# A change to a kernel

A Trainium2 kernel in raw Bass. Each change is traced through the code before it is run; then its result is given, and at the end why.

## The inputs

From the reference program:

~~~python
kernel_name = 'mk_flamingo_gated_d4_seqx_r4_b9c0dd'
~~~

The reference program's inputs, by name, type and shape:

~~~text
x: float32 [4, 1024, 256]
ctx_768: float32 [4, 77, 192]
mask_BxS2_bk0: bool [4, 77]
g_xattn: float32 [4]
g_ffn: float32 [4]
L0_xattn_ln_x_g: float32 [192]
L0_xattn_ln_x_b: float32 [192]
L0_xattn_ln_l_g: float32 [256]
L0_xattn_ln_l_b: float32 [256]
L0_xattn_qn_g: float32 [64]
L0_xattn_kn_g: float32 [64]
L0_xattn_Wq: float32 [256, 256]
L0_xattn_Wkv: float32 [512, 192]
L0_xattn_Wlkv: float32 [512, 256]
L0_xattn_Wo: float32 [256, 256]
L0_xattn_bo: float32 [256]
L0_ffn_router_w: float32 [256, 8]
L0_ffn_router_b: float32 [8]
L0_ffn_expert_w: float32 [8, 256, 256]
L0_ffn_expert_b: float32 [8, 256]
L1_xattn_Wq: float32 [256, 256]
L1_xattn_bq: float32 [256]
L1_xattn_Wk: float32 [192, 256]
L1_xattn_bk: float32 [256]
L1_xattn_Wv: float32 [192, 256]
L1_xattn_bv: float32 [256]
L1_xattn_Wo: float32 [256, 256]
L1_xattn_bo: float32 [256]
L1_ffn_gate_w: float32 [256, 8]
L1_ffn_w1: float32 [8, 256, 128]
L1_ffn_w2: float32 [8, 128, 256]
L1_ffn_w3: float32 [8, 256, 128]
L2_xattn_Wq: float32 [256, 1024]
L2_xattn_Wkv: float32 [192, 2048]
L2_xattn_Wproj: float32 [1024, 256]
L2_xattn_bproj: float32 [256]
L2_ffn_kernel: float32 [256, 256]
L2_ffn_bias: float32 [256]
L2_ffn_a: float32 [256, 16]
L2_ffn_b: float32 [16, 256]
L3_xattn_Wq: float32 [256, 256]
L3_xattn_bq: float32 [256]
L3_xattn_Wk: float32 [192, 256]
L3_xattn_bk: float32 [256]
L3_xattn_Wv: float32 [192, 256]
L3_xattn_bv: float32 [256]
L3_xattn_W1: float32 [256, 512]
L3_xattn_b1: float32 [512]
L3_xattn_W2: float32 [512, 256]
L3_xattn_b2: float32 [256]
L3_ffn_router_w: float32 [8, 256]
L3_ffn_w1: float32 [8, 256, 1024]
L3_ffn_b1: float32 [8, 1024]
L3_ffn_w2: float32 [8, 1024, 256]
L3_ffn_b2: float32 [8, 256]
~~~

## The kernel

This version passes the check below. Parts that the changes do not touch are left out, as marked.

~~~python
from contextlib import ExitStack, contextmanager
import concourse.bass as bass
from concourse import mybir
F32 = mybir.dt.float32
F32R = mybir.dt.float32r
BF16 = mybir.dt.bfloat16
U8 = mybir.dt.uint8
U32 = mybir.dt.uint32
ALU = mybir.AluOpType
ACT = mybir.ActivationFunctionType
AX = mybir.AxisListType
P = 128
B, S, D = 4, 1024, 256
T = S // P
DK = D // P
BLK = 512
NB = S // BLK
TB = BLK // P
M = 77
C = 192
C1 = C - P
E = 8
H0, DH0 = 4, 64
H1, DH1 = 16, 16
H2, DH2 = 16, 64
# ... lines 26 to 37 left out
COLS, at = {}, 0
# ... lines 39 to 45 left out
def flamingo_kernel(nc, a, out, upto=8):
    ctx = ExitStack()
    with ctx:
        named = []
        def sb(name, shape, dt=F32, stack=ctx):
            named.append(name)
            name = name if stack is ctx else f"{name}_{len(named)}"
            return stack.enter_context(nc.sbuf_tensor(name, shape, dt))
# ... lines 54 to 56 left out
        def bank(i, n=512):
            return psum[:, 512 * i:512 * i + n]
# ... lines 59 to 65 left out
        def stage(name, count):
            turn[0] ^= 1
            old = sem_banks[1 - turn[0]]
            named.append(name)
            with nc.Block(f"{name}_{len(named)}") as block:
                @block.sync
                def _(sp):
                    sp.sem_clear(range(old[0].num, old[-1].num + 1))
                yield block, sem_banks[turn[0]][:count]
# ... lines 75 to 106 left out
        def wsb(name, shape):
            return arena.enter_context(nc.sbuf_tensor(name, shape, F32))
        w0_qkv = wsb("w0_qkv", [P, DK, 3 * D])
        w0_ckv = wsb("w0_ckv", [P, 2, 2 * D])
        w0_o = wsb("w0_o", [P, DK, D])
        r0 = wsb("r0", [P, DK, E])
        e0_b = wsb("e0_b", [E, D])
        moe_w = wsb("moe_w", [P, DK, E * D])
        w1_q = wsb("w1_q", [P, DK, D])
        w1_k = wsb("w1_k", [P, 2, D])
        w1_v = wsb("w1_v", [P, 2, D])
        w1_o = wsb("w1_o", [P, DK, D])
# ... lines 119 to 125 stand in the diff
        lora_b = wsb("lora_b", [16, D])
        w3_q = wsb("w3_q", [P, DK, D])
        w3_k = wsb("w3_k", [P, 2, D])
        w3_v = wsb("w3_v", [P, 2, D])
        w3_1 = wsb("w3_1", [P, DK, 2 * D])
        w3_2 = wsb("w3_2", [P, 2 * DK, D])
        r3 = wsb("r3", [P, DK, E])
        def col(name, k=0):
            return cols[:, COLS[name] + k:COLS[name] + k + 1]
        def row(name):
            return rows[:, ROWS[name] * D:(ROWS[name] + 1) * D]
        def load(eng, group, *pairs):
            loads[group] = (sem("load_" + group), 16 * len(pairs))
            for dst, src in pairs:
                eng.dma_start(dst, src).then_inc(loads[group][0], 16)
        def loaded(eng, group):
            eng.wait_ge(*loads[group])
        def chunked(dst, src):
            n = src.shape[0]
            if n % P == 0:
                return [(dst[:, :, :], src.rearrange("(k p) n -> p k n", p=P))]
            return [(dst[:, 0, :], src[0:P, :]), (dst[0:n - P, 1, :], src[P:n, :])]
        def tiles_of(c):
            return range(c * TB, (c + 1) * TB)
        def tok(t):
            return slice(t * P, (t + 1) * P)
        def blk(c):
            return slice(c * BLK, (c + 1) * BLK)
# ... lines 154 to 160 left out
        def reload(sp, arrived, pairs):
            for dst, src in pairs:
                sp.dma_start(dst, src).then_inc(arrived, 16)
            sp.wait_ge(arrived, 16 * len(pairs))
        CONTEXT_SEMS = 10
        class Context:
            def __init__(self, sems, stack, base):
                (self.cs, self.ms, self.stated, self.added, self.powed, self.normed, self.masked, self.turned,
                 self.evac, self.rep) = sems
# ... lines 170 to 203 left out
            def vector_repeat(self, dve):
                dve.wait_ge(self.evac, 2)
# ... lines 206 to 210 left out
            def gpsimd(self, pool):
# ... lines 212 to 214 left out
                pool.tensor_tensor(self.rs[:, 1:2], self.rs[:, 0:1], neg_half[0:M, 0:1],
                                   ALU.pow).then_inc(self.powed, 1)
            def tensor(self, pe):
# ... lines 218 to 221 left out
                pe.wait_ge(self.normed, 1)
                pe.transpose(bank(n + 2, M), self.nrm[:, 0:P], ident[0:M, 0:M])
                pe.transpose(bank(n + 3, M)[0:C1, :], self.nrm[:, P:C], ident[0:M, 0:M]).then_inc(self.turned, 1)
            def scalar(self, act):
                n = self.base
                act.wait_ge(self.turned, 1)
                act.activation(ctxT[:, 0, :], bank(n, M), ACT.Copy).then_inc(self.evac, 1)
                act.activation(ctxT[0:C1, 1, :], bank(n + 1, M)[0:C1, :], ACT.Copy).then_inc(self.evac, 1)
                act.wait_ge(self.turned, 2)
                act.activation(cnT[:, 0, :], bank(n + 2, M), ACT.Identity, bias=col("ln_x_b", 0),
                               scale=col("ln_x_g", 0)).then_inc(self.evac, 1)
                act.activation(cnT[0:C1, 1, :], bank(n + 3, M)[0:C1, :], ACT.Identity,
                               bias=col("ln_x_b", 1)[0:C1, :], scale=col("ln_x_g", 1)[0:C1, :]).then_inc(self.evac, 1)
        with stage("prepare", 11 + CONTEXT_SEMS) as (block, (
                zeroed, selected, tanhed, maxed, absmax, scaled, rounded, gates, cleared, xs, measured,
                *sems)):
# ... lines 238 to 240 left out
            context = Context(sems, quant_tmp, 0)
            @block.sync
            def _(sp):
                load(sp, "cols", (cols[:, :], a["cols"]))
                sp.dma_start(x[:, :, :], a["x"][0].rearrange("(t p) d -> p t d", p=P)).then_inc(xs, 16)
                context.sync(sp, 0)
                load(sp, "w0", *chunked(w0_qkv, a["w0_qkv"]), *chunked(w0_ckv, a["w0_ckv"]),
                     *chunked(w0_o, a["w0_o"]))
                load(sp, "rows", (rows[:, :], a["rows"]))
                load(sp, "kern", *chunked(kern, a["L2_ffn_kernel"]))
                load(sp, "e0", *chunked(r0, a["L0_ffn_router_w"]), (e0_b[:, :], a["L0_ffn_expert_b"]),
                     *moe0_weights())
# ... lines 253 to 259 stand in the diff
                     *chunked(w3_v, a["w3_v"]), *chunked(w3_1, a["L3_xattn_W1"]),
                     *chunked(w3_2, a["L3_xattn_W2"]), *chunked(r3, a["r3"]))
                sp.wait_ge(cleared, 1)
                zrows = slots_in.rearrange("(n p r) d -> n p (r d)", p=P, r=T)
                load(sp, "zero", *[(zrows[n].rearrange("p (r z) -> p r z", z=P),
# ... lines 265 to 268 left out
            def _(pe):
                pe.wait_ge(selected, 8)
                context.tensor(pe)
# ... lines 272 to 310 left out
            def _(act):
                loaded(act, "cols")
                act.activation(tg[:, :], cols[:, COLS["gates"]:COLS["gates"] + 8], ACT.Tanh).then_inc(tanhed, 1)
                context.scalar(act)
            @block.vector
            def _(dve):
                dve.memset(zeros[:, :], 0.0).then_inc(cleared, 1)
# ... lines 318 to 338 left out
                dve.tensor_scalar(wq8[:, :, :], wq8[:, :, :], magic, None, ALU.subtract).then_inc(rounded, 1)
                dve.wait_ge(rounded, 2)
                dve.tensor_scalar(wq8[:, :, :], wq8[:, :, :], -8.0, 7.0, ALU.max, ALU.min).then_inc(rounded, 1)
# ... lines 342 to 347 stand in the diff
                self.stated, self.varied, self.added, self.powed, self.normed, self.turned, self.evac = sems
                self.st = sb("st", [P, T, 6], stack=stack)
                self.mv = sb("mv", [P, T, 2], stack=stack)
# ... lines 351 to 363 left out
            def normalise(self, dve, c):
                dve.wait_ge(self.powed, c + 1)
                for t in tiles_of(c):
                    dve.tensor_scalar(xn[:, t, :], x[:, t, :], self.mv[:, t, 0:1], self.rs[:, 1, t:t + 1],
                                      ALU.subtract, ALU.mult).then_inc(self.normed, 1)
            def gpsimd(self, pool):
                for c in range(NB):
# ... lines 371 to 374 left out
                    pool.tensor_tensor(self.rs[:, 1, ts], self.rs[:, 0, ts], neg_half[:, ts],
                                       ALU.pow).then_inc(self.powed, 1)
            def tensor(self, pe):
                for c in range(NB):
                    for t in tiles_of(c):
                        pe.wait_ge(self.normed, t + 1)
# ... lines 381 to 383 left out
            def scalar(self, act):
                for c in range(NB):
                    act.wait_ge(self.turned, DK * TB * (c + 1))
                    for k in range(DK):
                        act.activation(xT[:, k, blk(c)], bank(DK * c + k), ACT.Copy).then_inc(self.evac, 1)
        def add_bias(pool, name, biased):
            for t in range(T):
                pool.tensor_tensor(x[:, t, :], x[:, t, :], row(name), ALU.add).then_inc(biased, 1)
        def first_norm_stage(b):
            with stage("norm0", 8) as (block, (added, powed, scaled, normed, ready, normed_act, turned, evac)), \
                    ExitStack() as tmp:
                rs = sb("rs", [P, 6, T], stack=tmp)
                v0, r, v1, r1, both, offset = (rs[:, i, :] for i in range(6))
                mean, var = mv0[:, :, 0], mv0[:, :, 1]
                @block.gpsimd
                def _(pool):
                    pool.tensor_scalar(v0, var, EPS, None, ALU.add).then_inc(added, 1)
                    pool.wait_ge(added, 1)
                    pool.tensor_tensor(r, v0, neg_half[:, 0:T], ALU.pow).then_inc(powed, 1)
                    pool.wait_ge(scaled, 3)
                    pool.tensor_tensor(r1, v1, neg_half[:, 0:T], ALU.pow).then_inc(powed, 1)
# ... lines 405 to 422 left out
                def _(pe):
                    for t in range(T):
                        pe.wait_ge(normed_act if t % 2 else normed, t // 2 + 1)
                        for k in range(DK):
                            pe.transpose(bank(DK * (t // TB) + k)[:, tok(t % TB)], xn[:, t, tok(k)],
                                         ident[:, :]).then_inc(turned, 1)
                @block.scalar
                def _(act):
                    act.wait_ge(ready, 1)
                    act.wait_ge(sent, b * (16 * T))
                    for t in range(1, T, 2):
                        act.activation(xn[:, t, :], x[:, t, :], ACT.Identity, scale=both[:, t:t + 1],
                                       bias=offset[:, t:t + 1]).then_inc(normed_act, 1)
                    for c in range(NB):
                        act.wait_ge(turned, DK * TB * (c + 1))
                        for k in range(DK):
                            act.activation(xT[:, k, blk(c)], bank(DK * c + k), ACT.Identity,
                                           bias=col("ln_l_b", k), scale=col("ln_l_g", k)).then_inc(evac, 1)
        def project_stage(name, o_tok, w, group, chunks, gate):
            with stage(name, 4 + NORM_SEMS) as (block, (turned, evac, summed, updated, *sems)), \
                    ExitStack() as tmp:
                oT = sb("oT", [P, 2, chunks, P], stack=tmp)
                norm = Norm(sems, tmp)
                per = (chunks + 3) // 4
                @block.tensor
                def _(pe):
                    loaded(pe, group)
                    def turn_tile(t):
                        if t >= 2:
                            pe.wait_ge(evac, per * (t - 1))
# ... lines 453 to 456 left out
                    for t in range(T):
                        if t + 1 < T:
                            turn_tile(t + 1)
                        pe.wait_ge(evac, per * (t + 1))
# ... lines 461 to 465 left out
                        mm.then_inc(summed, 1)
                    norm.tensor(pe)
                @block.scalar
                def _(act):
                    for t in range(T):
                        act.wait_ge(turned, chunks * (t + 1))
                        if t >= 2:
                            act.wait_ge(summed, t - 1)
                        for i in range(per):
                            n = min(4, chunks - 4 * i)
                            act.activation(oT[:, t % 2, 4 * i:4 * i + n, :],
                                           bank(per * (t % 2) + i, n * P).rearrange("p (k q) -> p k q", q=P),
                                           ACT.Copy).then_inc(evac, 1)
                    norm.scalar(act)
                @block.vector
                def _(dve):
                    for t in range(T):
                        dve.wait_ge(summed, t + 1)
                        dve.scalar_tensor_tensor(out=x[:, t, :], in0=bank(6 + t % 2, D), scalar=tg[:, gate:gate + 1],
                                                 in1=x[:, t, :], op0=ALU.mult, op1=ALU.add).then_inc(updated, 1)
                        dve.wait_ge(updated, t + 1)
                        norm.vector(dve, t)
                @block.gpsimd
                def _(pool):
                    norm.gpsimd(pool)
        def halves(h):
            return (slice(64 * (h % 2), 64 * (h % 2) + 64), slice(64 - 64 * (h % 2), 128 - 64 * (h % 2)))
        NPT = 4
        def probs(n):
            return xn[:, 2 * (n % NPT):2 * (n % NPT) + 2, :].rearrange("p t d -> p (t d)")
        NK0 = T + 1
        KEYS0 = S + M
# ... lines 498 to 511 stand in the diff
                @block.tensor
                def _(pe):
                    loaded(pe, "w0")
                    def turn_tile(j):
                        n = key_rows(j)
# ... lines 517 to 522 stand in the diff
                                              ident[0:n, 0:n])
                        mm.then_inc(turned, 1)
                    for j in range(NK0):
                        if j >= QB:
                            pe.wait_ge(normed, j - QB + 1)
                            pe.wait_ge(squared, j - QB + 1)
                        if j >= 2:
                            pe.wait_ge(v_evac, j - 1)
                        if j < T:
# ... lines 532 to 534 left out
                            mm.then_inc(qk_done, 1)
# ... lines 536 to 538 left out
                            mm.then_inc(v_done, 1)
                        else:
# ... lines 541 to 543 left out
                            mm.then_inc(qk_done, 1)
                            for k, r in enumerate((P, C1)):
                                mm = pe.matmul(bank(2 + j % 2)[0:M, 0:D], cnT[0:r, k, :], w0_ckv[0:r, k, D:2 * D],
                                               start=(k == 0), stop=(k == 1))
                            mm.then_inc(v_done, 1)
                        if j >= 2:
                            turn_tile(j - 2)
                    turn_tile(NK0 - 2)
                    turn_tile(NK0 - 1)
                @block.scalar
                def _(act):
                    def evacuate(j):
                        act.wait_ge(turned, j + 1)
# ... lines 557 to 567 stand in the diff
                        n = key_rows(j)
                        lo = 0 if j < T else D
                        act.wait_ge(qk_done, j + 1)
                        if j >= 2:
# ... lines 572 to 578 stand in the diff
                            evacuate(j - 2)
                    evacuate(NK0 - 2)
                    evacuate(NK0 - 1)
                @block.vector
                def _(dve):
                    def scale_tile(j):
                        n = key_rows(j)
                        h = 0 if j < T else H0
                        dve.wait_ge(powed, j + 1)
                        if j >= 2:
                            dve.wait_ge(turned, j - 1)
                        dve.tensor_tensor(qk[0:n, j % 2, h * DH0:].rearrange("p (h d) -> p h d", d=DH0),
# ... lines 591 to 605 stand in the diff
                        dve.wait_ge(squared, j + 1)
                        dve.tensor_reduce(ss[0:n, j, h:], sq[0:n, j % 2, h * DH0:].rearrange("p (h d) -> p h d", d=DH0),
                                          AX.X, ALU.add).then_inc(summed, 1)
# ... lines 609 to 623 stand in the diff
                        pool.wait_ge(summed, j + 1)
                        pool.tensor_scalar(fl[0:n, j, h:], ss[0:n, j, h:], 1.0 / DH0, 1e-16, ALU.mult,
                                           ALU.max).then_inc(floored, 1)
# ... lines 627 to 632 stand in the diff
                    scored, maxed, turned, shifted, sdone, edone, pv, ok, recd, summed, updated, *sems)), \
                    ExitStack() as tmp:
                norm = Norm(sems, tmp)
                mx = sb("mx", [P, 2, TB], stack=tmp)
                shift = sb("shift", [1, 2, BLK], BF16, stack=tmp)
                rc = sb("rc", [P, BLK], stack=tmp)
                UNITS = H0 * NB
                MAX_AT = (1, 3, 5, 6)
                R = NK0 + 1
# ... lines 642 to 645 left out
                def ring(u, j):
                    return bank(3 + (u * R + j + 1) % 3)
                @block.tensor
                def _(pe):
# ... lines 650 to 665 left out
                    def bank_free(u, j):
# ... lines 667 to 672 left out
                        else:
                            pe.wait_ge(edone, v * NK0 + i)
                    def turn_max(u):
                        pe.wait_ge(maxed, TB * (u + 1))
                        bank_free(u, -1)
                        for q in range(TB):
                            mm = pe.transpose(ring(u, -1)[0:1, tok(q)], mx[:, u % 2, q:q + 1], ident[:, :])
                        mm.then_inc(turned, 1)
                    def scores(u, j):
                        h, c = unit(u)
                        w = key_rows(j)
# ... lines 684 to 691 stand in the diff
                        h = unit(u)[0]
                        n = u * NK0 + j
                        w = key_rows(j)
# ... lines 695 to 701 stand in the diff
                    turn_max(0)
                    for n in range(UNITS * NK0 + 2):
                        u, j = divmod(n, NK0)
                        if u < UNITS:
                            scores(u, j)
                        if n >= 2:
                            values(*divmod(n - 2, NK0))
                        if u + 1 < UNITS and j in MAX_AT:
                            score_max(u + 1, MAX_AT.index(j))
                        if u + 1 < UNITS and j == NK0 - 2:
                            turn_max(u + 1)
                    for t in range(T):
                        if t % TB == 0:
                            pe.wait_ge(ok, UNITS - NB + t // TB + 1)
                        if t == 3:
                            pe.wait_ge(edone, UNITS * NK0)
# ... lines 718 to 722 left out
                        mm.then_inc(summed, 1)
# ... lines 724 to 726 left out
                def _(act):
                    for n in range(UNITS * NK0):
# ... lines 729 to 733 left out
                        act.activation(probs(n)[0:w, :], ring(u, j)[0:w, :], ACT.Exp,
                                       scale=float(DH0) ** -0.5,
                                       bias=(mask_col[:, 0:1] if j == T else 0.0)).then_inc(edone, 1)
                    norm.scalar(act)
                @block.gpsimd
                def _(pool):
                    norm.gpsimd(pool)
                @block.vector
                def _(dve):
# ... lines 743 to 751 left out
                    def outputs(u):
                        h, c = unit(u)
                        dve.wait_ge(pv, NK0 * (u + 1))
# ... lines 755 to 759 left out
                        dve.tensor_tensor(oT[mine, h // 2, blk(c)], bank(6 + u % 2)[mine, :], rc[mine, :],
# ... lines 761 to 766 left out
                    for t in range(T):
                        dve.wait_ge(summed, t + 1)
                        dve.scalar_tensor_tensor(out=x[:, t, :], in0=bank(t % 6, D), scalar=tg[:, 0:1],
# ... lines 770 to 779 stand in the diff
                self.high, self.low = sems
                self.w = [sb(f"moe_{j}", [P, DK, E * D], F32R, stack=stack) for j in "hl"]
                self.x = [sb(f"xT_{j}", [P, DK, S], F32R, stack=stack) for j in "hl"]
                pair = [slice(2 * D * p, 2 * D * (p + 1)) for p in range(E // 2)]
                self.pieces = ([(xT[:, :, blk(0)], *(v[:, :, blk(0)] for v in self.x))] +
                               [(moe_w[:, :, r], *(v[:, :, r] for v in self.w)) for r in pair] +
                               [(xT[:, :, blk(1)], *(v[:, :, blk(1)] for v in self.x))])
            def scalar(self, act):
                for whole, high, low in self.pieces:
                    act.activation(high, whole, ACT.Copy).then_inc(self.high, 1)
            def vector(self, dve):
                for n, (whole, high, low) in enumerate(self.pieces):
                    dve.wait_ge(self.high, n + 1)
                    dve.tensor_tensor(low, whole, high.bitcast(F32), ALU.subtract).then_inc(self.low, 1)
            def product(self, pe, out_, t, p):
                if t == 0:
                    pe.wait_ge(self.low, p + 2)
                if t == TB and p == 0:
                    pe.wait_ge(self.low, len(self.pieces))
# ... lines 799 to 822 left out
        def moe0_stage():
            with stage("moe0", 11 + NORM_SEMS + Split.SEMS) as (block, (
                    logged, centred, exped, step, weighted, turned, wt_ready, mm_done, added, bias_done, updated,
                    *sems)), ExitStack() as tmp:
                norm = Norm(sems[:NORM_SEMS], tmp)
                split = Split(sems[NORM_SEMS:], tmp)
# ... lines 829 to 837 left out
                def _(pe):
# ... lines 839 to 849 left out
                    def bias(t):
# ... lines 851 to 856 left out
                    for t in range(T):
                        for p in range(PAIRS):
# ... lines 859 to 861 left out
                            split.product(pe, bank(n % NBK), t, p).then_inc(mm_done, 1)
# ... lines 863 to 882 left out
                def _(pool):
                    norm.gpsimd(pool)
                @block.vector
                def _(dve):
# ... lines 887 to 894 left out
                    dve.tensor_tensor(lg[:, :, :], lg[:, :, :], over(total), ALU.subtract).then_inc(centred, 1)
# ... lines 896 to 903 left out
                    for t in range(T):
# ... lines 905 to 912 left out
                        dve.wait_ge(bias_done, t + 1)
                        dve.wait_ge(added, E * (t + 1))
                        dve.tensor_tensor(x[:, t, :], bank(5 + t % 2, D), x[:, t, :], ALU.add).then_inc(updated, 1)
# ... lines 916 to 924 stand in the diff
                ex = sb("ex", [P, T, E], stack=tmp)
                one1 = sb("one1", [P, T, E], stack=tmp)
                one2 = sb("one2", [P, T, E], stack=tmp)
                wt = sb("wt", [P, T, E], stack=tmp)
                s1 = sb("s1", [P, 5, T], stack=tmp)
                sl = sb("sl", [P, 2, 2, P], stack=tmp)
                gh = sb("gh", [P, 2, 2, P], stack=tmp)
# ... lines 932 to 937 stand in the diff
                    for t in range(T):
                        for k in range(DK):
                            mm = pe.matmul(bank(7)[:, E * t:E * (t + 1)], xT[:, k, tok(t)], r1[:, k, :],
                                           start=(k == 0), stop=(k == DK - 1))
                    mm.then_inc(logged, 1)
                    def up(n):
# ... lines 944 to 946 left out
                        split.product(pe, bank(n % 3), t, p).then_inc(up_done, 1)
                    def turn_pair(n):
                        pe.wait_ge(gated_h, n + 1)
                        if n >= 2:
                            pe.wait_ge(evac, n - 1)
# ... lines 952 to 954 left out
                    def down_pair(n):
                        t, p = divmod(n, PAIRS)
                        pe.wait_ge(evac, n + 1)
# ... lines 958 to 972 left out
                def _(act):
# ... lines 974 to 977 left out
                    def evacuate(n):
# ... lines 979 to 981 left out
                        act.activation(gT[:, n % 2, :, :], bank(3 + n % 2, D).rearrange("p (i q) -> p i q", q=P),
                                       ACT.Copy).then_inc(evac, 1)
                    for n in range(N + 2):
                        if n < N:
# ... lines 986 to 989 left out
                            for i in range(2):
                                e = 2 * p + i
                                act.activation(sl[:, n % 2, i, :], bank(n % 3)[:, i * D:i * D + P], ACT.Silu,
                                               scale=wt[:, t, e:e + 1]).then_inc(silued, 1)
# ... lines 994 to 997 left out
                def _(pool):
                    norm.gpsimd(pool)
# ... lines 1000 to 1041 left out
        def small_prepare_stage(name, group, bias_row, clip, wq, wk, wv, bq, qT, qTb, kbd, kbdb, vbig, shift):
            with stage(name, 15) as (block, (q_done, q_evac, q_bf, k_done, k_evac, k_bf, v_done, v_evac, biased,
# ... lines 1044 to 1047 left out
                def _(sp):
                    if clip:
                        reload(sp, arrived, moe1_weights())
# ... lines 1051 to 1110 left out
                def _(act):
                    for i in range(G * NB):
                        c, g = divmod(i, G)
                        act.wait_ge(q_done, i + 1)
                        act.activation(qT[:, g, blk(c)], bank(i % 2), ACT.Identity,
                                       bias=col(bq, g)).then_inc(q_evac, 1)
                    for c in range(NB):
                        act.wait_ge(turned, c + 1)
                        act.activation(shift[:, blk(c)], bank(c)[0:H1, :], ACT.Copy,
                                       scale=-1.0).then_inc(shifted, 1)
# ... lines 1121 to 1160 left out
                def _(pool):
                    for i in range(G * NB):
                        c, g = divmod(i, G)
                        pool.wait_ge(q_evac, i + 1)
                        pool.tensor_copy(qTb[:, g, blk(c)], qT[:, g, blk(c)]).then_inc(q_bf, 1)
                    for g in range(G):
                        pool.tensor_copy(vbig[:, :, g, DH1::DH1 + 1], head_of_row[:, :, :])
                    add_bias(pool, bias_row, biased)
        def small_attend_stage(name, qT, kbd, vbig, shift, o_tok):
            with stage(name, 5) as (block, (sdone, edone, pv, recd, ok)), ExitStack() as tmp:
# ... lines 1171 to 1208 left out
                def _(act):
                    for n in range(NB * N):
                        c, g, ch = where(n)
                        w = CH[ch][1]
                        act.wait_ge(sdone, n + 1)
                        if n >= NPT:
                            act.wait_ge(pv, n - NPT + 1)
                        act.activation(pt[0:w, n % NPT, :], bank(n % 4)[0:w, :], ACT.Exp,
                                       scale=float(DH1) ** -0.5).then_inc(edone, 1)
# ... lines 1218 to 1233 left out
        def clipped_attend_stage(name, qT, kbd, vbig, shift, o_tok):
            with stage(name, 7) as (block, (sdone, clipped, shifted, edone, pv, recd, ok)), ExitStack() as tmp:
# ... lines 1236 to 1275 left out
                def _(act):
                    for n in range(NB * N):
                        c, g, ch = where(n)
                        w = CH[ch][1]
                        act.wait_ge(shifted, n + 1)
                        if n >= NPT:
                            act.wait_ge(pv, n - NPT + 1)
                        act.activation(pt[0:w, n % NPT, :], sc[0:w, n % NPT, :], ACT.Exp,
                                       scale=float(DH1) ** -0.5).then_inc(edone, 1)
# ... lines 1285 to 1314 left out
        def attend2_stage(kT, kTb, v_aug):
            with stage("attend2", 27 + NORM_SEMS) as (block, (
                    q_done, q_evac, q_bf, scored, maxed, turned, shifted, sdone, edone, pv, recd, ok, o_turned,
                    o_low, o_high, summed, updated, arrived, k_done, k_evac, k_bf, v_done, v_evac, k_cleared,
                    v_cleared, xn_cleared, biased, *sems)), ExitStack() as tmp:
                norm = Norm(sems, tmp)
                qT = sb("qT2", [P, 3, BLK], stack=tmp)
                qTb = sb("qTb2", [P, 3, BLK], BF16, stack=tmp)
                o_tok = sb("o2", [P, TB, H2 * DH2], stack=tmp)
                oT = sb("oT2", [P, 2, KC2, P], stack=tmp)
                mx = sb("mx", [P, TB, 2], stack=tmp)
                shift = sb("shift", [2, BLK], BF16, stack=tmp)
                rc = sb("rc", [P, 2, TB], stack=tmp)
                UNITS = NB * KC2
# ... lines 1329 to 1334 stand in the diff
                    def queries(u):
                        c, k = divmod(u, KC2)
                        if u:
# ... lines 1338 to 1340 left out
                        for kc in range(DK):
                            mm = pe.matmul(bank(0), w2_q[:, kc, tok(k)], xT[:, kc, blk(c)],
# ... lines 1343 to 1374 left out
                    def values(u, i):
# ... lines 1376 to 1381 left out
                        if n == 0:
                            pe.wait_ge(v_evac, 2)
# ... lines 1384 to 1447 left out
                def _(act):
# ... lines 1449 to 1479 left out
                    for u in range(UNITS):
                        for i in range(2):
# ... lines 1482 to 1487 left out
                            act.activation(probs(n)[0:M, :], bank(4 + i)[0:M, :], ACT.Exp,
                                           scale=float(DH2) ** -0.5).then_inc(edone, 1)
# ... lines 1490 to 1498 left out
                def _(pool):
                    pool.memset(xn[:, :, :], 0.0).then_inc(xn_cleared, 1)
                    for u in range(UNITS):
                        if u == 2:
                            add_bias(pool, "bproj", biased)
                        pool.wait_ge(q_evac, u + 1)
                        if u >= 3:
                            pool.wait_ge(scored, 2 * (u - 2))
                        pool.tensor_copy(qTb[:, u % 3, :], qT[:, u % 3, :]).then_inc(q_bf, 1)
                    norm.gpsimd(pool)
# ... lines 1509 to 1589 left out
                def _(act):
                    for c in range(NB):
                        act.wait_ge(a_done, c + 1)
                        act.activation(lowT[:, c, :], bank(c)[0:16, :], ACT.Copy).then_inc(a_evac, 1)
                    norm.scalar(act)
                @block.gpsimd
                def _(pool):
                    add_bias(pool, "bias2", biased)
                    norm.gpsimd(pool)
                @block.vector
                def _(dve):
                    for t in range(T):
                        dve.wait_ge(summed, t + 1)
                        dve.wait_ge(biased, t + 1)
                        dve.scalar_tensor_tensor(out=x[:, t, :], in0=bank(2 + t % 4, D), scalar=tg[:, 6:7],
                                                 in1=x[:, t, :], op0=ALU.mult, op1=ALU.add).then_inc(updated, 1)
                        dve.wait_ge(updated, t + 1)
                        norm.vector(dve, t)
# ... lines 1608 to 1657 left out
                def _(pool):
                    norm.gpsimd(pool)
                @block.vector
                def _(dve):
                    for t in range(T):
                        dve.wait_ge(summed, t + 1)
                        dve.scalar_tensor_tensor(out=x[:, t, :], in0=bank(6 + t % 2, D), scalar=tg[:, 3:4],
                                                 in1=x[:, t, :], op0=ALU.mult, op1=ALU.add).then_inc(updated, 1)
                        dve.wait_ge(updated, t + 1)
                        norm.vector(dve, t)
# ... lines 1668 to 1677 left out
                before = sb("before", [P, T + 1, E], stack=tmp)
# ... lines 1679 to 1682 left out
                def _(sp):
                    sp.dma_start(residual.rearrange("(b t p) d -> b p t d", p=P, t=T)[bass.ds(b, 1)]
                                 .rearrange("o p t d -> p (o t) d"), x[:, :, :]).then_inc(saved, 16)
                    context.sync(sp, following)
                    sp.wait_ge(saved, 16)
                    sp.dma_start(x[:, :, :], a["x"][bass.ds(following, 1), :, :]
                                 .rearrange("o (t p) d -> p (o t) d", p=P)).then_inc(xs, 16)
                    sp.wait_ge(xs, 16)
# ... lines 1691 to 1704 left out
                def _(act):
                    act.wait_ge(centred, 1)
                    act.activation(ex[:, :, :], lg[:, :, :], ACT.Exp).then_inc(exped, 1)
                    context.scalar(act)
# ... lines 1709 to 1749 left out
                def _(pool):
                    context.gpsimd(pool)
                    loaded(pool, "zero")
                    pool.wait_ge(placed, 1)
                    for t in range(T):
                        pool.indirect_dma_start(out=slots_in, out_offset=bass.IndirectOffsetOnAxis(
                            ap=to[:, t:t + 1], axis=0), in_=xn[:, t, :], in_offset=None,
                            bounds_check=SLOTS - 1, oob_is_err=False).then_inc(sent, 16)
# ... lines 1758 to 1762 left out
                self.w1s = [[sb(f"ew1_{i}{j}", [P, DK, F3], F32R, stack=stack) for j in "hl"] for i in range(2)]
                self.w2s = [[sb(f"ew2_{i}{j}", [P, FC, D], F32R, stack=stack) for j in "hl"] for i in range(2)]
                self.tT = [[sb(f"etT_{i}{j}", [P, DK, CAP], F32R, stack=stack) for j in "hl"] for i in range(2)]
                self.hT = [sb(f"ehT_{j}", [P, FC, CAP], F32R, stack=stack) for j in "hl"]
                self.b1 = [sb(f"eb1_{i}", [P, FC], stack=stack) for i in range(2)]
                self.b2 = [sb(f"eb2_{i}", [P, D], stack=stack) for i in range(2)]
        class NextExpert:
            SEMS = 8
# ... lines 1771 to 1788 left out
            def arrived(self, sp):
# ... lines 1790 to 1792 left out
            def pieces(self):
# ... lines 1794 to 1809 left out
            def vector_tokens(self, dve):
                high, low = self.ex.tT[self.i]
# ... lines 1812 to 1827 left out
                def _(sp):
                    sp.wait_ge(sent, B * 16 * T)
                    nxt.sync(sp, 0)
                    nxt.arrived(sp)
                @block.tensor
                def _(pe):
                    nxt.tensor(pe)
                @block.scalar
                def _(act):
                    nxt.scalar(act)
                @block.vector
                def _(dve):
                    nxt.vector_weights(dve)
                    nxt.vector_tokens(dve)
        def expert_stage(e, ex, mine, following):
            (w1h, w1l), (w2h, w2l), (tTh, tTl), (hTh, hTl) = ex.w1s[mine], ex.w2s[mine], ex.tT[mine], ex.hT
            with stage("expert", 7 + NextExpert.SEMS) as (block, (up_done, gelued, high, low, down, biased, stored,
# ... lines 1845 to 1851 left out
                def _(sp):
                    if following is not None:
                        nxt.sync(sp, following)
                    for t in range(CT):
                        sp.wait_ge(biased, t + 1)
                        sp.dma_start(slots_out.rearrange("(e t p) d -> e t p d", e=E, p=P)[bass.ds(e, 1), t]
                                     .rearrange("o p d -> (o p) d"), eo[:, t, :]).then_inc(stored, 16)
                    sp.wait_ge(stored, 16 * CT)
                    if following is not None:
                        nxt.arrived(sp)
# ... lines 1862 to 1883 left out
                def _(act):
                    for n in range(2 * FC):
# ... lines 1886 to 1889 left out
                        act.activation(g[:, n % 2, :], bank(4 + n % 2, HALF), ACT.Gelu,
                                       bias=ex.b1[mine][:, f:f + 1]).then_inc(gelued, 1)
# ... lines 1892 to 1897 left out
                def _(dve):
                    for n in range(2 * FC):
# ... lines 1900 to 1902 left out
                        dve.tensor_tensor(hTl[:, f, r], g[:, n % 2, :], hTh[:, f, r].bitcast(F32),
                                          ALU.subtract).then_inc(low, 1)
                    def add_bias2(t):
                        dve.wait_ge(down, t + 1)
                        dve.tensor_tensor(eo[:, t, :], bank(6 + t % 2, D), ex.b2[mine][:, :], ALU.add).then_inc(biased, 1)
# ... lines 1908 to 1914 left out
        def combine_stage(i, buffers):
            x2, got = buffers
            with stage("combine", 4) as (block, (xs, indexed, summed, stored)), ExitStack() as tmp:
# ... lines 1918 to 1921 left out
                def _(sp):
# ... lines 1923 to 1925 left out
                    for b in range(2):
                        for h in range(NB):
                            sp.wait_ge(summed, (b * NB + h + 1) * TB)
# ... lines 1929 to 1933 left out
                def _(dve):
                    dve.tensor_copy(idx[:, :], slot[:, bass.ds(i * (2 * T), 2 * T)]).then_inc(indexed, 1)
                    dve.tensor_copy(pr[:, :], prob[:, bass.ds(i * (2 * T), 2 * T)]).then_inc(indexed, 1)
                    dve.wait_ge(indexed, 2)
                    dve.wait_ge(xs, 32)
                    for n in range(2 * T):
                        b, t = divmod(n, T)
                        dve.wait_ge(fetched[n], i * 16 + 16)
                        dve.scalar_tensor_tensor(out=x2[:, b, t, :], in0=got[:, n, :], scalar=pr[:, n:n + 1],
                                                 in1=x2[:, b, t, :], op0=ALU.mult, op1=ALU.add).then_inc(summed, 1)
                @block.gpsimd
                def _(pool):
                    pool.wait_ge(indexed, 1)
                    for n in range(2 * T):
                        pool.indirect_dma_start(out=got[:, n, :], out_offset=None, in_=slots_out,
                                                in_offset=bass.IndirectOffsetOnAxis(ap=idx[:, n:n + 1], axis=0),
                                                bounds_check=SLOTS - 1, oob_is_err=True).then_inc(fetched[n], 16)
        def small_buffers(stack):
            return (sb("qT1", [P, G, S], stack=stack), sb("qTb1", [P, G, S], BF16, stack=stack),
                    sb("kbd", [P, G, GM], stack=stack), sb("kbdb", [P, G, GM], BF16, stack=stack),
                    sb("vbig", [P, len(CH), G, VW], stack=stack), sb("shift1", [H1, S], BF16, stack=stack))
        with nc.Fori(0, B) as b:
# ... lines 1956 to 1966 stand in the diff
                moe0_stage()
            if upto > 2:
                with ExitStack() as tmp:
# ... lines 1970 to 1975 left out
            if upto > 4:
                with ExitStack() as tmp:
                    kT = sb("kT2", [P, H2, M], stack=tmp)
                    kTb = sb("kTb2", [P, KC2, M], BF16, stack=tmp)
                    v_aug = sb("v2", [P, H2, DH2 + 1], stack=tmp)
# ... lines 1981 to 1994 left out
                    def _(sp):
                        sp.dma_start(out.rearrange("(b t p) d -> b p t d", p=P, t=T)[bass.ds(b, 1)]
                                     .rearrange("o p t d -> p (o t) d"), x[:, :, :]).then_inc(dumped, 16)
                        sp.wait_ge(dumped, 16)
                        for group in loads:
                            loaded(sp, group)
# ... lines 2001 to 2061 left out
~~~

## The check

Each version is built for the chip and then run in the instruction-level simulator with its race detector on. The run must end, and the outputs must be finite and agree with the reference within bounds. A version can fail by a data race, a semaphore race, a deadlock, NaN or inf, wrong values, a read of memory that it has not written, or a refusal by the build. The simulator fills memory that was never written with NaN and refuses most reads of bytes that still belong to an earlier tile. The race detector takes semaphore waits and drains, with what follows from them, as order. Queue order serves between TensorE's matmuls and transposes, except in the row-tile case below; on another engine it does not order a compute instruction's write after an earlier compute instruction's read, whatever the distance. It also counts as data races, when nothing orders them, two engines on one PSUM bank and 32-partition quadrant, reads included; two matmuls from different row tiles of one tiling mode into one bank and quadrant; and two Pool instructions in which different Q7 cores both read or both write the same 16 partitions, the cores being counted from each operand's start partition. A wait on an engine's compute instruction covers its earlier compute instructions. Most reads of SBUF or PSUM bytes last written under another tensor's name are refused, padding included.

## Change 1, to the kernel above

~~~diff
--- before.py
+++ after.py
@@ -119,7 +119,7 @@
         r1 = wsb("r1", [P, DK, E])
         e1_down = wsb("e1_down", [P, E, D])
         w2_q = wsb("w2_q", [P, DK, H2 * DH2])
-        w2_kv = wsb("w2_kv", [P, 2, 2 * H2 * DH2])
+        w2_kv = moe_w
         w2_o = wsb("w2_o", [P, H2 * DH2 // P, D])
         wq8 = wsb("wq8", [P, DK, D])
         lora_a = wsb("lora_a", [P, DK, 16])
@@ -253,7 +253,7 @@
                 load(sp, "w1", *chunked(w1_q, a["L1_xattn_Wq"]), *chunked(w1_k, a["w1_k"]),
                      *chunked(w1_v, a["w1_v"]), *chunked(w1_o, a["L1_xattn_Wo"]))
                 load(sp, "e1", *chunked(r1, a["L1_ffn_gate_w"]), (e1_down[:, :, :], a["L1_ffn_w2"].rearrange("e p n -> p e n")))
-                load(sp, "w2", *chunked(w2_q, a["L2_xattn_Wq"]), *chunked(w2_kv, a["L2_xattn_Wkv"]),
+                load(sp, "w2", *chunked(w2_q, a["L2_xattn_Wq"]),
                      *chunked(w2_o, a["L2_xattn_Wproj"]))
                 load(sp, "lora", *chunked(lora_a, a["L2_ffn_a"]), (lora_b[:, :], a["L2_ffn_b"]))
                 load(sp, "w3", *chunked(w3_q, a["L3_xattn_Wq"]), *chunked(w3_k, a["w3_k"]),
@@ -342,6 +342,10 @@
                 dve.wait_ge(rounded, 3)
                 dve.tensor_scalar(wq8[:, :, :], wq8[:, :, :], kscale[:, 2:3], None, ALU.mult).then_inc(rounded, 1)
             quant_tmp.close()
+        def exact3(pe, out_, ah, al, bh, bl, first, last):
+            pe.matmul(out_, ah, bh, start=first, stop=False)
+            pe.matmul(out_, ah, bl, start=False, stop=False)
+            return pe.matmul(out_, al, bh, start=False, stop=last)
         NORM_SEMS = 7
         class Norm:
             def __init__(self, sems, stack):
@@ -498,14 +502,15 @@
         def key_rows(j):
             return P if j < T else M
         def qkv0_stage(qT, kT, qTb, kTb, v_aug):
-            with stage("qkv0", 12) as (block, (qk_done, v_done, squared, summed, floored, powed, normed, turned,
-                                               evac, v_evac, cleared, biased)), ExitStack() as tmp:
+            with stage("qkv0", 13) as (block, (qk_done, v_done, squared, summed, floored, powed, normed, turned,
+                                               evac, low, v_evac, cleared, biased)), ExitStack() as tmp:
                 sq = xn[:, 0:4, :].rearrange("p (i z) d -> p i (z d)", i=2)
                 qk = xn[:, 4:8, :].rearrange("p (i z) d -> p i (z d)", i=2)
                 ss = sb("ss", [P, NK0, 2 * H0], stack=tmp)
                 fl = sb("fl", [P, NK0, 2 * H0], stack=tmp)
                 ri = sb("ri", [P, NK0, 2 * H0], stack=tmp)
-                v_pairs = v_aug[:, :, :, :].rearrange("p j (k i) (z d) -> p (j k) (i z) d", i=2, z=2)
+                v_pairs = v_aug[:, :, :, :].rearrange("p j k (z d) -> p (j k) z d", z=3)
+                (qT_h, qT_l), (kT_h, kT_l) = qT, kT
                 QB = 3
                 def qk_bank(j):
                     return bank((0, 1, 6)[j % QB])
@@ -517,6 +522,7 @@
                         pe.wait_ge(normed, j + 1)
                         if j >= 2:
                             pe.wait_ge(evac, j - 1)
+                            pe.wait_ge(low, j - 1)
                         first = 0 if j < T else DK
                         for i in range(first, 2 * DK):
                             mm = pe.transpose(bank(4 + j % 2)[:, i * P:i * P + n], qk[0:n, j % 2, tok(i)],
@@ -557,11 +563,13 @@
                         n = key_rows(j)
                         both = bank(4 + j % 2).rearrange("p (i q) -> p i q", q=P)[:, :, 0:n]
                         if j < T:
-                            act.activation(qT[:, :, tok(j)], both[:, 0:DK, :], ACT.Identity,
+                            act.activation(qT_h[:, :, tok(j)], both[:, 0:DK, :], ACT.Identity,
+                                           scale=col("qn_g"), bias=0.0)
+                            act.activation(qTb[:, :, tok(j)], both[:, 0:DK, :], ACT.Identity,
                                            scale=col("qn_g"), bias=0.0)
                         for i in range(2):
                             r = slice(DH0 * i, DH0 * (i + 1))
-                            op = act.activation(kT[r, i::2, j * P:j * P + n], both[r, DK:2 * DK, :], ACT.Identity,
+                            op = act.activation(kT_h[r, i::2, j * P:j * P + n], both[r, DK:2 * DK, :], ACT.Identity,
                                                 scale=col("kn_g")[r, :], bias=0.0)
                         op.then_inc(evac, 1)
                     for j in range(NK0):
@@ -572,7 +580,7 @@
                             act.wait_ge(summed, j - 1)
                         act.activation(sq[0:n, j % 2, lo:], qk_bank(j)[0:n, lo:], ACT.Square).then_inc(squared, 1)
                         act.wait_ge(v_done, j + 1)
-                        act.activation(v_pairs[0:n, j * DK:(j + 1) * DK, 0::3, :],
+                        act.activation(v_pairs[0:n, j * DK:(j + 1) * DK, 0::2, :],
                                        bank(2 + j % 2, D)[0:n, :].rearrange("p (k i d) -> p k i d", i=2, d=DH0),
                                        ACT.Copy).then_inc(v_evac, 1)
                         if j >= 2:
@@ -591,15 +599,26 @@
                                           qk_bank(j)[0:n, h * DH0:].rearrange("p (h d) -> p h d", d=DH0),
                                           ri[0:n, j, h:].unsqueeze(2).to_broadcast([n, 2 * H0 - h, DH0]),
                                           ALU.mult).then_inc(normed, 1)
-                    def bf_tile(j):
+                    def low_tile(j):
                         n = key_rows(j)
+                        ks = slice(j * P, j * P + n)
                         dve.wait_ge(evac, j + 1)
+                        both = bank(4 + j % 2).rearrange("p (i q) -> p i q", q=P)[:, :, 0:n]
                         if j < T:
-                            dve.tensor_copy(qTb[:, :, tok(j)], qT[:, :, tok(j)])
+                            dve.scalar_tensor_tensor(out=qT_l[:, :, tok(j)], in0=both[:, 0:DK, :], scalar=col("qn_g"),
+                                                     in1=qT_h[:, :, tok(j)].bitcast(F32), op0=ALU.mult,
+                                                     op1=ALU.subtract)
                         for i in range(2):
                             r = slice(DH0 * i, DH0 * (i + 1))
-                            dve.tensor_copy(kTb[r, :, j * P:j * P + n], kT[r, i::2, j * P:j * P + n])
-                    dve.memset(v_pairs[:, :, 1:3, :], 1.0)
+                            op = dve.scalar_tensor_tensor(out=kT_l[r, i::2, ks], in0=both[r, DK:2 * DK, :],
+                                                          scalar=col("kn_g")[r, :],
+                                                          in1=kT_h[r, i::2, ks].bitcast(F32), op0=ALU.mult,
+                                                          op1=ALU.subtract)
+                        op.then_inc(low, 1)
+                        for i in range(2):
+                            r = slice(DH0 * i, DH0 * (i + 1))
+                            dve.tensor_copy(kTb[r, :, ks], kT_h[r, i::2, ks].bitcast(F32))
+                    dve.memset(v_pairs[:, :, 1, :], 1.0)
                     for j in range(NK0):
                         n = key_rows(j)
                         h = 0 if j < T else H0
@@ -609,15 +628,12 @@
                         if j:
                             scale_tile(j - 1)
                         if j >= 3:
-                            bf_tile(j - 3)
+                            low_tile(j - 3)
                     scale_tile(NK0 - 1)
                     for j in range(NK0 - 3, NK0):
-                        bf_tile(j)
+                        low_tile(j)
                 @block.gpsimd
                 def _(pool):
-                    for i in range(2):
-                        pool.memset(kT[DH0 * (1 - i):DH0 * (2 - i), i::2, :], 0.0).then_inc(cleared, 1)
-                    pool.wait_ge(cleared, 2)
                     for j in range(NK0):
                         n = key_rows(j)
                         h = 0 if j < T else H0
@@ -627,6 +643,10 @@
                         pool.wait_ge(floored, j + 1)
                         pool.tensor_tensor(ri[0:n, j, h:], fl[0:n, j, h:], neg_half[0:n, h:2 * H0],
                                            ALU.pow).then_inc(powed, 1)
+                    pool.wait_ge(powed, NK0)
+                    for n, (part, i) in enumerate((part, i) for part in kT for i in range(2)):
+                        pool.memset(part[DH0 * (1 - i):DH0 * (2 - i), i::2, :].bitcast(F32), 0.0).then_inc(cleared, 1)
+                        pool.wait_ge(cleared, n + 1)
                     add_bias(pool, "bo0", biased)
         def attend0_stage(qT, kT, qTb, kTb, v_aug, oT):
             with stage("attend0", 11 + NORM_SEMS) as (block, (
@@ -684,8 +704,9 @@
                         if j == 0:
                             pe.wait_ge(shifted, u + 1)
                         bank_free(u, j)
-                        pe.matmul(ring(u, j)[0:w, :], kT[:, h, j * P:j * P + w], qT[:, h // 2, blk(c)],
-                                  start=True, stop=False)
+                        ks = slice(j * P, j * P + w)
+                        exact3(pe, ring(u, j)[0:w, :], kT[0][:, h, ks], kT[1][:, h, ks], qT[0][:, h // 2, blk(c)],
+                               qT[1][:, h // 2, blk(c)], True, False)
                         pe.matmul(ring(u, j)[0:w, :], ones_bf[0:1, 0:w], shift[:, u % 2, :],
                                   start=False, stop=True).then_inc(sdone, 1)
                     def values(u, j):
@@ -695,7 +716,7 @@
                         pe.wait_ge(edone, n + 1)
                         if j == 0 and u >= 2:
                             pe.wait_ge(ok, u - 1)
-                        pe.matmul(bank(6 + u % 2), v_aug[0:w, j, h, :], probs(n)[0:w, :],
+                        pe.matmul(bank(6 + u % 2), v_aug[0:w, j, h // 2, 64 * (h % 2):64 * (h % 2) + P], probs(n)[0:w, :],
                                   start=(j == 0), stop=(j == NK0 - 1)).then_inc(pv, 1)
                     for q in range(TB):
                         score_max(0, q)
@@ -770,10 +791,6 @@
                                                  in1=x[:, t, :], op0=ALU.mult, op1=ALU.add).then_inc(updated, 1)
                         dve.wait_ge(updated, t + 1)
                         norm.vector(dve, t)
-        def exact3(pe, out_, ah, al, bh, bl, first, last):
-            pe.matmul(out_, ah, bh, start=first, stop=False)
-            pe.matmul(out_, ah, bl, start=False, stop=False)
-            return pe.matmul(out_, al, bh, start=False, stop=last)
         class Split:
             SEMS = 2
             def __init__(self, sems, stack):
@@ -916,9 +933,9 @@
                         dve.wait_ge(updated, t + 1)
                         norm.vector(dve, t)
         def moe1_stage():
-            with stage("moe1", 12 + NORM_SEMS + Split.SEMS) as (block, (
+            with stage("moe1", 13 + NORM_SEMS + Split.SEMS) as (block, (
                     logged, centred, exped, step, weighted, up_done, silued, gated_h, turned, evac, down, updated,
-                    *sems)), ExitStack() as tmp:
+                    arrived, *sems)), ExitStack() as tmp:
                 norm = Norm(sems[:NORM_SEMS], tmp)
                 split = Split(sems[NORM_SEMS:], tmp)
                 lg = sb("lg", [P, T, E], stack=tmp)
@@ -932,6 +949,10 @@
                 gT = sb("gT", [P, 2, 2, P], stack=tmp)
                 PAIRS = E // 2
                 N = T * PAIRS
+                @block.sync
+                def _(sp):
+                    sp.wait_ge(split.low, len(split.pieces))
+                    reload(sp, arrived, chunked(w2_kv, a["L2_xattn_Wkv"]))
                 @block.tensor
                 def _(pe):
                     loaded(pe, "e1")
@@ -1329,6 +1350,7 @@
                 KH = KC2 // 2
                 @block.sync
                 def _(sp):
+                    sp.wait_ge(v_done, 2)
                     reload(sp, arrived, moe0_weights())
                 @block.tensor
                 def _(pe):
@@ -1956,11 +1978,11 @@
             at_start = turn[0]
             first_norm_stage(b)
             with ExitStack() as tmp:
-                qT = sb("qT0", [P, DK, S], stack=tmp)
-                kT = sb("kT0", [P, H0, KEYS0 + 3], stack=tmp)
+                qT = [sb(f"qT0_{j}", [P, DK, S], F32R, stack=tmp) for j in "hl"]
+                kT = [sb(f"kT0_{j}", [P, H0, KEYS0 + 3], F32R, stack=tmp) for j in "hl"]
                 qTb = sb("qTb0", [P, DK, S], BF16, stack=tmp)
                 kTb = sb("kTb0", [P, DK, KEYS0 + 3], BF16, stack=tmp)
-                v_aug = sb("v0", [P, NK0, H0, 2 * DH0], stack=tmp)
+                v_aug = sb("v0", [P, NK0, DK, 3 * DH0], stack=tmp)
                 qkv0_stage(qT, kT, qTb, kTb, v_aug)
                 attend0_stage(qT, kT, qTb, kTb, v_aug, xT)
             if upto > 1:
~~~

### Trace

**Step 1, the hunks in order.**
1. `w2_kv = moe_w`: its own [P,2,2048] F32 tensor is gone.
2. The prepare load "w2" drops the w2_kv pairs.
3. `exact3` moves up, with its body unchanged.
4. qkv0: 13 semaphores (`low` added), `v_pairs` re-cut, qT and kT unpacked into h/l.
5. `turn_tile` also waits on `low`.
6. `evacuate` writes qT_h, qTb and kT_h from banks 4/5.
7. The V evacuation uses `0::2`.
8. `bf_tile` becomes `low_tile`; the memset goes to block 1.
9. The Pool memsets move behind the loop and number four.
10. attend0 scores use `exact3`; values take a 128-column window of v_aug.
11. moe1: semaphore `arrived` and a sync program that reloads w2_kv.
12. attend2: sync waits `v_done` 2 before reloading the moe0 weights.
13. New allocations for qT, kT and v_aug.

**Step 2, the alias.** moe_w is `[P, DK, E * D]` = [128,2,2048]. The old w2_kv was [128,2,2·16·64] = [128,2,2048]. Shape, dtype and name now agree, and moe_w is made earlier in the same list. The source has C = 192 rows, so `chunked` gives two pairs, rows 0:128 at k=0 and rows 0:64 at k=1. `reload` waits for 32, which is the full count for two DMAs. `loads["w2"]` takes its count from `len(pairs)`, so the waits of `loaded(pe, "w2")` shrink with it.

**Step 3, may the reload in moe1 overwrite a live reader?** `split.pieces` has 1 + 4 + 1 = 6 entries. Activation reads each piece and increments `high`; Vector waits `high` n+1, reads it and increments `low`. So `low` = 6 implies that all six Activation reads and all six Vector reads have finished. `product` reads `self.w`, not moe_w. The sync program waits `split.low` 6 and then writes, so every printed reader is covered. The stage cannot end before `sp.wait_ge(arrived, 32)`, so attend2 finds the weights present. The semaphore count is 12 old names plus `arrived` = 13, matching the unpacking.

**Step 4, the other end in attend2.** Keys and values are made on TensorE from w2_kv, and moe0's weights then land on it. `values` waits `v_evac` 2, which fits two value products. A wait on `v_done` 2 covers earlier TensorE instructions. The key matmuls are in left-out lines; if they precede the value products, as names and counts suggest, they are covered. No printed line contradicts that. In the next trip moe0 finds its weights, and the L1 prepare reloads moe1's as before.

**Step 5, V layout.** v_aug is [P,9,2,192], and `v_pairs` is [P,18,3,64]. For tile j, `v_pairs[0:n, 2j:2j+2, 0::2, :]` is [n,2,2,64], equal to the bank view. Blocks 0 and 2 take heads 2k and 2k+1; block 1 is ones. Head 0 reads columns 0:128 (V, ones): V on rows 0–63, sum on 64–127. Head 1 reads 64:192 (ones, V): the mirror. That is what `halves` returns. For j=8 only 77 rows are read and written.

**Step 6, does any PSUM access in qkv0 collide?** Tile 0 uses bank 4. Activation reads it three or four times, and its last read increments `evac`. `low_tile(0)` waits `evac` 1 and reads bank 4 with `scalar_tensor_tensor`; the last of these increments `low`. TensorE writes bank 4 again in `turn_tile(2)`, after `evac` 1 and `low` 1. Activation's next read of bank 4 waits `turned` 3, hence follows that write. Tile 8: `evac` 7 and `low` 7 free tile 6's bank. Each side is ordered.

**Step 7, does the extra wait close a cycle?** `turn_tile(t)` runs in TensorE trip t+2 and needs `low_tile(t-2)`, which Vector runs in trip t+1. That needs `evac` t-1, from Activation trip t, which needs `turn_tile(t-2)` in TensorE trip t. Vector's trip t+1 needs `squared` t+2, from the product of TensorE trip t+1. Everything required lies earlier. Tail: `turn_tile(7)` needs `low` 6, from `low_tile(5)` in Vector trip 8. `turn_tile(8)` needs `scale_tile(8)` and `low_tile(6)`; the latter needs `evacuate(6)`, Activation trip 8. `low_tile(7)` then follows `evacuate(7)`. The chain ends.

**Step 8, operands of the new Vector work.** `scalar_tensor_tensor` has one PSUM input, one SBUF input and a [rows,1] pointer; the PSUM page of the Trainium skill allows one PSUM tensor input. For i=1 all operands start at partition 64. The value is x·g minus its rounded copy, the residue wanted. The bitcast on `high` is used the same way in `Split`. `kTb` is copied from kT_h after `evac`; qTb comes straight from the bank, in order before the increment. Both serve the maximum, so a small rounding change only moves the shift.

**Step 9, the Pool memsets.** The first waits `powed` 9, so earlier Pool work is done. The four start at partitions 64, 0, 64, 0, and each is followed by `pool.wait_ge(cleared, n + 1)`. The rows are disjoint from those Activation and Vector write: heads 0 and 2 get data on rows 0–63 and zeros on 64–127, heads 1 and 3 the reverse. No printed line of qkv0 reads the zero rows. The zeros reach both parts of kT before attend0.

Is a write through `.bitcast(F32)` acceptable for bytes a float32r matmul reads? Zero has the same bits either way; whether the builder wants a float32r producer, the Trainium skill does not say.

**Step 10, the scores.** `exact3(..., True, False)` issues start, middle, middle; the K=1 bf16 matmul stops the group and increments `sdone`. Output is [w,512], one bank. At j=8, w=77 and `ks` = 1024:1101, inside 1104. The sum is hh + hl + lh, enough accuracy. The 77-column float32r stationary is new; the tensor pages state no parity rule.

**Step 11, space.** Per partition: w2_kv −16384, qT +8192, kT +17664, v_aug −4608: net +4864 bytes during layer 0. Other stages of the batch loop gain 16384. Layer 0 buffers are 74048 bytes, and the full total cannot be formed from printed lines. moe0 alone holds 49152 bytes of split tiles plus its others, and formerly stood beside the 16384 as well. No overflow is shown.

**Step 12, weighing.** No ordering or index fault appeared. The riskiest access is the reload over moe_w; `sp.wait_ge(split.low, len(split.pieces))` closes the front and `sp.wait_ge(v_done, 2)` the back. Left as doubts are a builder rule on float32r producers or odd widths, and space. A pass is expected.

Verdict before the run: it passes the check (chance of passing: 74 in 100).

### Result

The version passed the check.

## Why change 1 passed

A near version failed with a data race:

~~~text
RaceCondition: Serialization hazard (Pool instruction with Q7 core 4 writing SBUF partitions 64-79 then Pool instruction with Q7 core 0 writing SBUF partitions 64-79): the earlier instruction is Pool instruction #58 and engine Pool is only synchronized with Pool instructions through #57 when the current instruction issues; two Q7 cores both reading, or both writing, the same 16 SBUF partitions at the same time can corrupt data and hang the Pool engine (seen on trn2 hardware). Make the Pool engine wait for the earlier instruction's completion before it issues the current one.
Earlier instruction:
[cut]
~~~

From that version to this one:

~~~diff
--- before.py
+++ after.py
@@ -644,4 +644,5 @@
                         pool.tensor_tensor(ri[0:n, j, h:], fl[0:n, j, h:], neg_half[0:n, h:2 * H0],
                                            ALU.pow).then_inc(powed, 1)
+                    pool.wait_ge(powed, NK0)
                     for n, (part, i) in enumerate((part, i) for part in kT for i in range(2)):
                         pool.memset(part[DH0 * (1 - i):DH0 * (2 - i), i::2, :].bitcast(F32), 0.0).then_inc(cleared, 1)
~~~

The easiest place to break is the Pool program of qkv0, where the `memset`s of kT moved from before the loop to after it. At j = 8, n = 77, the loop's last instruction writes `ri[0:n, j, h:]` from partition 0, so Q7 core 4 writes partitions 64–76. The first `memset` takes `part[DH0 * (1 - i):DH0 * (2 - i), i::2, :]` with i = 0, partitions 64–127. Cores are counted from that start, so core 0 writes 64–79.

The rule comes from the check and the message: two Q7 cores must not both write the same 16 partitions unless the earlier instruction has completed. The GPSIMD page agrees that consecutive Pool instructions are no barrier.

The line that holds is `pool.wait_ge(powed, NK0)`; the near version differs by that line alone. Its message gives core 4 then core 0 on 64–79, Pool synchronised only through #57. Instruction #58 is likely the last pow, since `pool.wait_ge(floored, j + 1)` covers the `tensor_scalar` before it.

After that, `pool.wait_ge(cleared, n + 1)` follows each `memset`, the fourth included, so `add_bias`, starting at partition 0, is covered as well. Before the change the `memset`s stood first and `pool.wait_ge(cleared, 2)` parted them from the loop.

On a chip. No chip run of this version is shown, and a pass in the simulator leaves that open.

The trace in hindsight. Step 9 decided it: it quotes the `powed` 9 wait and the starts 64, 0, 64, 0, but gives the reason only as "earlier Pool work is done". It does not name the hazard of two cores on partitions 64–79.

Step 6 is loose in "Activation reads it three or four times". `evacuate` reads the bank four times for tiles 0–7 (qT_h, qTb, two kT_h halves) and twice for tile 8; the ordering argument stands. Step 5's "only 77 rows are read and written" holds for V but not for the ones: `dve.memset(v_pairs[:, :, 1, :], 1.0)` writes all 128 rows of tile 8 too.

Step 3's account of what `product` reads, step 4's key-product order and step 8's "Both serve the maximum" rest on left-out lines.

The pass settles, for the build and simulator, the doubts over the bitcast `memset`, the 77-column float32r operand and space. The sums of step 11 (4864, 74048, 49152) recount correctly.

To carry over. When a Pool instruction is moved behind others, compare the start partitions of neighbouring operands: where different starts put different Q7 cores on the same 16 partitions, look for a wait on the earlier instruction's completion.
